# A change to a kernel

A Trainium2 kernel in raw Bass. Each change is traced through the code before it is run; then its result is given, and at the end why.

## The inputs

From the reference program:

~~~python
kernel_name = 'mk_xattn_seq_d4_seqx_r8_eb9bf3'
~~~

The reference program's inputs, by name, type and shape:

~~~text
x: float32 [8, 100, 256]
ctx_1024: float32 [8, 1444, 128]
pos_1xS: int32 [1, 100]
mask_BxS2_bk0: bool [8, 1444]
mask_BxS_ik0: int32 [8, 100]
L0_xattn_ln_q_g: float32 [256]
L0_xattn_ln_q_b: float32 [256]
L0_xattn_Wq: float32 [256, 1024]
L0_xattn_Wkv: float32 [128, 2048]
L0_xattn_Wo: float32 [1024, 256]
L0_xattn_attn_gate: float32 [1]
L0_xattn_ln_ff_g: float32 [256]
L0_xattn_ln_ff_b: float32 [256]
L0_xattn_W1: float32 [256, 1024]
L0_xattn_W2: float32 [1024, 256]
L0_xattn_ff_gate: float32 [1]
L1_xattn_ln_in_w: float32 [256]
L1_xattn_ln_post_attn_w: float32 [256]
L1_xattn_ln_post_cross_w: float32 [256]
L1_xattn_v_qkv: float32 [256, 768]
L1_xattn_l_qkv: float32 [256, 768]
L1_xattn_v_dense: float32 [256, 256]
L1_xattn_l_dense: float32 [256, 256]
L1_xattn_cq_w: float32 [256, 128]
L1_xattn_ckv_w: float32 [128, 256]
L1_xattn_cdense_w: float32 [128, 256]
L1_xattn_v_gate: float32 [256, 688]
L1_xattn_v_up: float32 [256, 688]
L1_xattn_v_down: float32 [688, 256]
L1_xattn_l_gate: float32 [256, 688]
L1_xattn_l_up: float32 [256, 688]
L1_xattn_l_down: float32 [688, 256]
L2_xattn_W_mem: float32 [256, 128]
L2_xattn_W_gate: float32 [256, 512]
L2_xattn_b_gate: float32 [256]
L2_xattn_norm_w: float32 [256]
L3_xattn_W_mem: float32 [256, 128]
L3_xattn_W_gate: float32 [256, 512]
L3_xattn_b_gate: float32 [256]
L3_xattn_norm_w: float32 [256]
~~~

## The kernel

This version passes the check below. Parts that the changes do not touch are left out, as marked.

~~~python
import numpy as np
import concourse.bass as bass
from concourse import mybir
from contextlib import ExitStack
FP32 = mybir.dt.float32
FP32R = mybir.dt.float32r
U8 = mybir.dt.uint8
I32 = mybir.dt.int32
ALU = mybir.AluOpType
ACT = mybir.ActivationFunctionType
AX = mybir.AxisListType
P = 128
# ... lines 13 to 15 left out
C = D // P
# ... lines 17 to 25 left out
CHUNKS = 12
FULL = 10
TAIL = (SK - FULL * P) // 2
assert FULL * P + 2 * TAIL == SK
def chunk_rows(c):
    return P if c < FULL else TAIL
def chunk_start(c):
    return c * P if c < FULL else FULL * P + (c - FULL) * TAIL
# ... lines 34 to 44 stand in the diff
    return 2 * n if n < HEADS // 2 else 2 * n - HEADS + 1
LEAD = 1024
def batch_counts(a):
    nu = sum(len(g) for g in a["groups"])
    ng, nt, nq = len(a["groups"]), len(a["tiles"]), len(a["q_pieces"])
# ... lines 50 to 56 stand in the diff
STARTED_BY = dict(sync=["raw_t", "raw_n", "raw_m", "q_in"],
                  vector=["t_hi", "n_hi", "bias", "q_lo", "s_neg", "nmax", "rden", "pt_lo", "o_ev"],
                  gpsimd=["t_lo", "n_lo", "qbd", "diag"],
                  scalar=["q_hi", "p_exp", "pt_hi", "rb_sb", "c_ev"],
                  tensor=["q_mm", "s_mm", "t_mm", "pv_mm", "rb_mm", "c_mm"])
def build_layers(nc, ins, out):
    ctx = ExitStack()
    with ctx:
        def sb(name, shape, dt=FP32):
            return ctx.enter_context(nc.sbuf_tensor(name, shape, dt))
        def sem(name):
            return ctx.enter_context(nc.semaphore(name))
# ... lines 69 to 75 stand in the diff
        tlo = sb("tlo", [P, 2, SK], FP32R)
        nhi = sb("nhi", [P, 2, CHUNKS, DM], FP32R)
        nlo = sb("nlo", [P, 2, CHUNKS, DM], FP32R)
        pthi = sb("pthi", [P, 3, 512], FP32R)
        ptlo = sb("ptlo", [P, 3, 512], FP32R)
# ... lines 81 to 87 stand in the diff
        eps6 = sb("eps6", [P, 1])
        vm = sb("vm", [P, T])
        cossin = sb("cossin", [P, 2, S])
        late = sb("late", [P, SK // 4])
# ... lines 92 to 100 stand in the diff
        rstat = late[0:S, P + S:P + S + 6 * HEADS].rearrange("p (j n) -> p j n", j=2)
# ... lines 102 to 115 stand in the diff
        wq = wflat[:, 0:2048].rearrange("p (c n) -> p c n", c=C)
        wo = wflat[:, 0:2048].rearrange("p (c n) -> p c n", c=8)
        w1 = wflat[:, 2048:4096].rearrange("p (c n) -> p c n", c=C)
        w2 = wflat[:, 4096:6144].rearrange("p (c n) -> p c n", c=8)
        wqkv = wflat[:, 6144:9216].rearrange("p (e c n) -> p e c n", e=2, c=C)
# ... lines 121 to 148 left out
        ctxT = xn
        rotated = work[:, 4736:5536].rearrange("p (j t) -> p j t", j=2)
# ... lines 151 to 163 left out
        A = {n: sem(n) for names in STARTED_BY.values() for n in names}
# ... lines 165 to 178 left out
        consts = sem("consts")
# ... lines 180 to 225 left out
        def wait(eng, l, name, i, j, k=0):
            eng.wait_ge(A[name], at(l, name, i, j, k))
        def carry_wait(eng, name):
            eng.sem_inc(passed[name], 1)
        def next_batch(i, j):
            return i, j + 1
        def q_batch(a, i, j):
            return (i, j + 1) if len(a["groups"]) > 1 else (i, j + 2)
        def plan(a, k, nxt, after_next=False):
            groups = a["groups"]
            if len(groups) == 1:
                return ([(a["s_slots"][j], ("s", 0, 0, j)) for j in range(3)] if nxt else []) + \
                    ([(a["q_slot"], ("q", 0))] if after_next else [])
            last = k == len(groups) - 1
            ng = 0 if last else k + 1
            items = [("s", ng, u, j) for u in range(len(groups[ng])) for j in range(3)] if nxt or not last else []
            q_items = [("q", x) for x in range(len(a["q_pieces"]))] if nxt else []
            if k == len(groups) - 2:
                items += q_items
            n = len(items)
            return [(m * a["item_slots"] // n, it) for m, it in enumerate(items)]
        def unit_index(a, g, u):
            return sum(len(x) for x in a["groups"][:g]) + u
        def unit_col(a, g, u):
            return sum(sum(x) for x in a["groups"][:g]) + sum(a["groups"][g][:u])
        def slot_of(a, g, u, j):
            odd = (g if len(a["groups"]) > 1 else j) % 2
            return 4 * odd + u
# ... lines 254 to 262 left out
        def _(sp):
# ... lines 264 to 277 left out
            def attention_loads(l, ready=None, first=False):
# ... lines 279 to 284 left out
                def load_queries(i, j):
# ... lines 286 to 297 left out
                    elif l == 1:
                        sp.dma_start(qb[:, j, 0:S], cq[:, bass.ds(b * S, S)]).then_inc(A["q_in"], 16)
# ... lines 300 to 340 left out
            sp.wait_ge(consts, 2)
# ... lines 342 to 393 left out
        def _(pe):
# ... lines 395 to 399 left out
            def bank(t, m):
                return ps[:, 4 * t + m % 4, 0:HALF]
            def half(ap, t):
                return ap[:, t * HALF:(t + 1) * HALF]
            def norm(n, centre):
                if centre:
                    for t in range(2):
                        if n == 0:
                            pe.wait_ge(load_x[t], 16)
                            pe.wait_ge(consts, 1)
# ... lines 410 to 421 stand in the diff
                    ready(t)
                    for m in range(tiles):
                        if m >= 4:
                            pe.wait_ge(ev[name], t * tiles + m - 3)
                        ops = operands(t, m)
                        rows = ops[0][0].shape[1]
                        for n, (w, v) in enumerate(ops):
                            last = pe.matmul(bank(t, m)[0:rows, :], w, v, start=n == 0, stop=n == len(ops) - 1)
                        last.then_inc(mm[name], 1)
            def gate_chunk(l, t, m):
                for n in range(4):
                    last = pe.matmul(bank(t, m), wgate[:, n, m * P:(m + 1) * P],
                                     half((x if n < 2 else mc)[:, n % 2, :], t), start=n == 0, stop=n == 3)
                last.then_inc(mm[f"g{l}"], 1)
            def attention(l):
                a = ATTS[l]
                groups, tiles, ring = a["groups"], a["tiles"], a["ring"]
                nu = sum(len(g) for g in groups)
                nq, nt, ngr = len(a["q_pieces"]), len(tiles), len(groups)
                def q_piece(i, j, xq):
                    p = j % 2
                    c0, c1 = q_cols(a, xq)
                    if xq < 3:
                        wait(pe, l, "s_neg", i, j - 1, 3 * nu - 3 + xq + 1)
# ... lines 446 to 449 left out
                    elif xq == 0:
                        wait(pe, l, "q_in", i, j, 16)
                    dst = ps[:, xq % 3, :]
                    if l == 0:
                        h0, h1 = a["q_pieces"][xq]
                        for n in range(h0, h1):
                            h = head_at(n)
                            r = DH0 * (h % 2)
                            last = pe.matmul(dst[:, (n - h0) * S:(n - h0 + 1) * S], wk0[r:r + DH0, h // 2, :],
                                             qb[r:r + DH0, p, (h // 2) * S:(h // 2 + 1) * S], start=True, stop=True)
                    elif l == 1:
                        last = pe.matmul(dst[:, 0:c1 - c0], wck, qbd1[:, c0:c1], start=True, stop=True)
# ... lines 462 to 466 left out
                def s_piece(i, j, g, u, jj):
# ... lines 468 to 475 left out
                    if n < 3:
                        if nq == 1 and n > 0:
                            wait(pe, l, "s_neg", i, j - 1, 3 * nu - 3 + n + 1)
                        else:
                            wait(pe, l, "q_lo", i, j, nq if nq == 1 else nq - 3 + n + 1)
                    else:
                        wait(pe, l, "s_neg", i, j, n - 2)
                    k0, k1 = PIECES[jj]
                    dst = ps[0:m, jj, 0:k1 - k0]
                    for r, (w, v) in enumerate([(qhi, thi), (qhi, tlo), (qlo, thi)]):
                        last = pe.matmul(dst, w[:, p, col:col + m], v[:, p, k0:k1], start=r == 0, stop=r == 2)
                    last.then_inc(A["s_mm"], 1)
                def t_tile(i, j, k, c):
                    tt = k * nt + c
                    if c == 0:
                        wait(pe, l, "p_exp", i, j, unit_index(a, k, len(groups[k]) - 1) + 1)
                    wait(pe, l, "pt_lo", i, j, tt - ring + 1)
                    dst = ps[:, 3 + tt % ring, :]
                    off = 0
                    for ch in tiles[c]:
                        kr, ks = chunk_rows(ch), chunk_start(ch)
                        for u, rows in enumerate(groups[k]):
                            src = wide[0:rows, slot_of(a, k, u, j), ks:ks + kr]
                            last = pe.transpose(dst[0:kr, off:off + rows], src, ident[0:rows, 0:rows])
                            off += rows
                    last.then_inc(A["t_mm"], 1)
                def pv_tile(i, j, k, c):
                    p = j % 2
                    tt = k * nt + c
                    if c == 0:
                        wait(pe, l, "n_lo", i, j, 1)
                        wait(pe, l, "o_ev", i, j, k)
                    wait(pe, l, "pt_lo", i, j, tt + 1)
                    w = sum(groups[k])
                    for n, ch in enumerate(tiles[c]):
                        kr = chunk_rows(ch)
                        for r, (lh, rh) in enumerate([(nhi, pthi), (nhi, ptlo), (nlo, pthi)]):
                            last = pe.matmul(ps[:, 6, 0:w], lh[0:kr, p, ch, :],
                                             rh[0:kr, tt % ring, n * w:(n + 1) * w],
# ... lines 515 to 529 stand in the diff
                    if xq == 0:
                        wait(pe, l, "o_ev", i, j, ngr)
                        wait(pe, l, "rb_sb", i, j, ngr)
                    else:
                        wait(pe, l, "c_ev", i, j, xq)
                    if l == 0:
                        for h in range(8 * xq, 8 * xq + 8):
                            r, c = DH0 * (h % 2), (h // 2 - 4 * xq) * S
                            n = next(n for n in range(HEADS) if head_at(n) == h)
                            last = pe.matmul(ps[r:r + DH0, 7, c:c + S], wv0[:, h * DH0:(h + 1) * DH0],
                                             outT[:, n * S:(n + 1) * S], start=True, stop=True)
                    elif l == 1:
                        for h in range(HEADS):
                            last = pe.matmul(ps[:, 7, 0:S], wcvh[:, h, :], outT[:, h * S:(h + 1) * S],
                                             start=h == 0, stop=h == HEADS - 1)
                    else:
                        for c in range(C):
                            last = pe.matmul(ps[:, 7, c * S:(c + 1) * S], wmemT[:, c * P:(c + 1) * P],
                                             outT[:, 0:S], start=True, stop=True)
                    last.then_inc(A["c_mm"], 1)
                def item(i, j, it):
                    if it[0] == "q":
                        q_piece(i, j, it[1])
                    else:
                        s_piece(i, j, *it[1:])
                def step(i, j, k, nxt, before=None, after_next=False):
                    last = k == ngr - 1
                    items = plan(a, k, nxt, after_next)
                    for s in range(nt + 2):
                        if s < nt:
                            t_tile(i, j, k, s)
                        for at_slot, it in items:
                            if at_slot == s:
                                item(*(q_batch(a, i, j) if it[0] == "q" else next_batch(i, j) if last else (i, j)), it)
                        if s >= 2:
                            pv_tile(i, j, k, s - 2)
                        if before is not None and s - a["c_slot"] in range(a["c_pieces"]):
                            c_piece(*before, s - a["c_slot"])
                        if s == a["rb_slot"]:
                            rb(i, j, k)
                        if ngr == 1 and not nxt and s in (1, 2):
                            if s == 1:
                                pe.wait_ge(A["c_ev"], at(l, "c_ev", B // 4, 0))
                                pe.wait_ge(A["s_neg"], done(l, "s_neg"))
# ... lines 574 to 704 left out
            for t in range(2):
# ... lines 706 to 708 left out
                for m in range(FC1):
                    rows = min(P, FF1 - m * P)
# ... lines 711 to 722 left out
                for m in range(C):
                    for n in range(2 * FC1):
                        e, c = n // FC1, n % FC1
                        rows = min(P, FF1 - c * P)
# ... lines 727 to 741 left out
        def _(act):
# ... lines 743 to 747 left out
            def bank(t, m):
                return ps[:, 4 * t + m % 4, 0:HALF]
            def tok(ap, t):
                return ap[:, :, t * HALF:(t + 1) * HALF]
            def norm(n, centre, eps):
                for t in range(2):
                    if centre:
                        act.wait_ge(centred, 2 * n + t + 1)
                        src = xc
# ... lines 757 to 759 left out
                    act.activation(tok(xn, t), tok(src, t), ACT.Square).then_inc(squared, 1)
                for t in range(2):
                    act.wait_ge(var_mm, 2 * n + t + 1)
                    act.activation(rstd[:, t * HALF:(t + 1) * HALF], bank(t, 1), ACT.Sqrt, bias=eps[:, 0:1],
                                   scale=1.0 / D)\
                       .then_inc(std_ok, 1)
            def x_ready(n, t):
                if n == 2:
                    act.wait_ge(ev["f2"], 2 * t + 2)
                elif n == 3:
                    act.wait_ge(ev["d1"], 2 * t + 2)
                elif n == 4:
# ... lines 772 to 774 left out
            def attention(l):
                a = ATTS[l]
                groups, tiles, ring = a["groups"], a["tiles"], a["ring"]
                nt, ngr = len(tiles), len(groups)
                scale = 1.0 if l < 2 else D ** -0.5
                def q_hi(i, j, xq):
                    wait(act, l, "q_mm", i, j, xq + 1)
                    c0, c1 = q_cols(a, xq)
                    act.activation(qhi[:, j % 2, c0:c1], ps[:, xq % 3, 0:c1 - c0], ACT.Copy, scale=scale)\
                       .then_inc(A["q_hi"], 1)
                def p_exp(i, j, g, u):
                    s = slot_of(a, g, u, j)
                    m = s_cols(a)
                    wait(act, l, "nmax", i, j, unit_index(a, g, u) + 1)
                    act.activation(wide[0:m, s, :], wide[0:m, s, :], ACT.Exp, bias=negmax[0:m, s:s + 1], scale=-1.0,
                                   accum_out=den[0:m, s:s + 1]).then_inc(A["p_exp"], 1)
                def pt_hi(i, j, k, c):
                    tt = k * nt + c
                    kr = chunk_rows(tiles[c][0])
                    w = sum(groups[k]) * len(tiles[c])
                    wait(act, l, "pv_mm", i, j, tt - ring + 1)
                    wait(act, l, "t_mm", i, j, tt + 1)
# ... lines 797 to 807 stand in the diff
                    if l == 0:
                        dst, w = big8[:, 4 * xq:4 * xq + 4, bass.ds(b * S, S)], 4
                    elif l == 1:
                        dst, w = cT[:, bass.ds(b * S, S)].unsqueeze(1), 1
                    else:
                        dst, w = mc[:, :, bass.ds(b * S, S)], 2
                    act.activation(dst, ps[:, 7, 0:w * S].rearrange("p (c t) -> p c t", c=w), ACT.Copy)\
                       .then_inc(A["c_ev"], 1)
                def step(i, j, k, nxt, before=None, after_next=False):
                    last = k == ngr - 1
                    items = plan(a, k, nxt, after_next)
                    bi = next_batch(i, j) if last else (i, j)
                    for s in range(nt + 2):
                        if s < nt:
                            pt_hi(i, j, k, s)
                        for at_slot, it in items:
                            if at_slot == s and it[0] == "q":
                                q_hi(*q_batch(a, i, j), it[1])
                        for at_slot, it in items:
                            if at_slot == s - a["exp_lag"] and it[0] == "s" and it[3] == 2:
                                p_exp(*bi, it[1], it[2])
                        if before is not None and s - a["c_slot"] in range(a["c_pieces"]):
                            c_out(*before, s - a["c_slot"])
                        if s == a["rb_slot"] + 1:
# ... lines 832 to 834 left out
                for u in range(len(groups[0])):
                    p_exp(0, 0, 0, u)
                if ngr == 1:
                    q_hi(0, 1, 0)
                step(0, 0, 0, True, after_next=True)
                if ngr > 1:
                    with act.Fori(0, B // 2 - 1) as i:
                        for j in range(2):
                            for k in range(1, ngr):
                                step(i, j, k, True)
                            step(i, j + 1, 0, True, before=(i, j))
                    for j in range(2):
                        for k in range(1, ngr):
# ... lines 848 to 858 left out
            act.wait_ge(consts, 1)
            norm(0, True, eps5)
            act.wait_ge(consts, 3)
# ... lines 862 to 873 left out
            for t in range(2):
                for m in range(8):
                    act.wait_ge(mm["f1"], 8 * t + m + 1)
                    act.activation(big8[:, m, t * HALF:(t + 1) * HALF], bank(t, m), ACT.Gelu).then_inc(ev["f1"], 1)
# ... lines 878 to 883 left out
            for b in range(B):
                act.wait_ge(mm["vt"], b + 1)
                act.activation(vtok[:, b, :], ps[0:S, b, 0:D], ACT.Copy).then_inc(ev["vt"], 1)
# ... lines 887 to 889 left out
            def sa_copies(i, j):
                for n in range(4):
# ... lines 892 to 894 left out
                    act.activation(ptself[:, 4 * n:4 * n + 4, :], ps[0:S, 4 + n % 2, 0:4 * S]
                                   .rearrange("p (h q) -> p h q", h=4), ACT.Copy).then_inc(sa_pt, 1)
            def sa_result(i, j):
                act.wait_ge(sa_ctt, i * 2 + (LEAD + j + 1))
                act.activation(ctxT[:, :, bass.ds((i * 2 + j) * S, S)],
                               ps[:, 7, 0:2 * S].rearrange("p (c t) -> p c t", c=C), ACT.Copy).then_inc(sa_out, 1)
# ... lines 901 to 918 left out
            for t in range(2):
                for m in range(FC1):
                    rows = min(P, FF1 - m * P)
# ... lines 922 to 936 left out
        def _(dve):
# ... lines 938 to 946 left out
            def bank(t, m):
                return ps[:, 4 * t + m % 4, 0:HALF]
# ... lines 949 to 952 left out
            def half(ap, c, t):
                return ap[:, c, t * HALF:(t + 1) * HALF]
            def norm(n, centre, g, bvec, dst=xn, experts=False):
# ... lines 956 to 963 left out
                for t in range(2):
# ... lines 965 to 967 left out
                    if experts:
# ... lines 969 to 971 left out
                        for e, re in enumerate((rv, rl)):
                            for c in range(C):
                                last = dve.scalar_tensor_tensor(xe[:, e, c, t * HALF:(t + 1) * HALF], half(src, c, t),
# ... lines 975 to 977 left out
                    for c in range(C):
                        d = half(dst, c, t)
                        last = dve.scalar_tensor_tensor(d, half(src, c, t), vcol(g, c), r, ALU.mult, ALU.mult)
# ... lines 981 to 984 left out
            def residual(name, gcol=None):
                for t in range(2):
                    for m in range(C):
                        dve.wait_ge(mm[name], 2 * t + m + 1)
                        xs = x[:, m, t * HALF:(t + 1) * HALF]
                        if gcol is None:
                            dve.tensor_tensor(xs, bank(t, m), xs, ALU.add).then_inc(ev[name], 1)
# ... lines 992 to 994 left out
            def attention(l, first=False):
                a = ATTS[l]
                groups, tiles, ring = a["groups"], a["tiles"], a["ring"]
                nu = sum(len(g) for g in groups)
                nt, ngr = len(tiles), len(groups)
                scale = 1.0 if l < 2 else D ** -0.5
                def t_hi(i, j):
                    wait(dve, l, "s_mm", i, j - 1, 0)
                    wait(dve, l, "raw_t", i, j, 16)
                    dve.tensor_copy(thi[:, j % 2, :], raw[:, 0:SK]).then_inc(A["t_hi"], 1)
                def n_hi(i, j):
                    wait(dve, l, "pv_mm", i, j - 1, 0)
                    wait(dve, l, "raw_n", i, j, 32)
                    dve.tensor_copy(nhi[:, j % 2, :, :], raw_ctx(l).rearrange("p (c d) -> p c d", c=CHUNKS)).then_inc(A["n_hi"], 1)
                def t_lo(i, j):
                    wait(dve, l, "t_hi", i, j, 1)
                    dve.tensor_tensor(tlo[:, j % 2, :], raw[:, 0:SK], thi[:, j % 2, :].bitcast(FP32), ALU.subtract)\
                       .then_inc(A["t_lo"], 1)
                def make_bias(i, j):
                    if l == 0:
                        wait(dve, l, "raw_m", i, j, 16)
                        dve.tensor_scalar(bias[:, j % 2, :], mask_u8, BIG, -BIG, ALU.mult, ALU.add)\
                           .then_inc(A["bias"], 1)
                def q_lo(i, j, xq):
                    c0, c1 = q_cols(a, xq)
                    wait(dve, l, "q_hi", i, j, xq + 1)
                    dve.scalar_tensor_tensor(qlo[:, j % 2, c0:c1], ps[:, xq % 3, 0:c1 - c0], scale,
                                             qhi[:, j % 2, c0:c1].bitcast(FP32), ALU.mult, ALU.subtract)\
                       .then_inc(A["q_lo"], 1)
                def s_neg(i, j, g, u, jj):
                    n = 3 * unit_index(a, g, u) + jj
                    s = slot_of(a, g, u, j)
# ... lines 1027 to 1030 left out
                    if jj == 0 and u == 0:
                        if n == 0 and l == 0:
                            wait(dve, l, "bias", i, j, 1)
                        wait(dve, l, "t_mm", i, j, (g - 1) * nt)
                    wait(dve, l, "s_mm", i, j, n + 1)
                    carry_wait(dve, "scores")
                    dve.tensor_tensor_reduce(out=wide[0:m, s, k0:k1], in0=ps[0:m, jj, 0:k1 - k0],
                                             in1=bias[0:m, j % 2 if l == 0 else 0, k0:k1], scale=-1.0, scalar=FMAX,
                                             op0=ALU.add, op1=ALU.min, accum_out=negmin3[0:m, s, jj:jj + 1])\
                       .then_inc(A["s_neg"], 1)
                def nmax(i, j, g, u):
                    s = slot_of(a, g, u, j)
# ... lines 1043 to 1053 stand in the diff
                    w = sum(groups[k]) * len(tiles[c])
                    wait(dve, l, "pt_hi", i, j, tt + 1)
# ... lines 1056 to 1069 stand in the diff
                    items = plan(a, k, nxt, after_next)
                    bi = next_batch(i, j) if last else (i, j)
                    nb = next_batch(i, j)
                    for s in range(nt + 2):
                        if s < nt and ngr == 1:
                            pt_lo(i, j, k, s)
                        for at_slot, it in items:
                            if at_slot == s:
                                if it[0] == "q":
                                    q_lo(*q_batch(a, i, j), it[1])
                                else:
                                    s_neg(*bi, *it[1:])
                                    if it[3] == 2:
# ... lines 1083 to 1091 stand in the diff
                            if k == 1 and s == 3:
                                n_hi(*nb)
                            if k == 1 and s == 6:
                                make_bias(*nb)
                        if ngr == 1 and s == a["n_slot"] and nxt:
                            n_hi(*nb)
# ... lines 1098 to 1106 stand in the diff
                    if ngr == 1:
                        t_lo(0, 0)
                if first:
                    return
                make_bias(0, 0)
                for xq in range(len(a["q_pieces"])):
                    q_lo(0, 0, xq)
                for u in range(len(groups[0])):
                    for jj in range(3):
                        s_neg(0, 0, 0, u, jj)
                    nmax(0, 0, 0, u)
                n_hi(0, 0)
                if ngr == 1:
# ... lines 1120 to 1127 stand in the diff
                            step(i, j, k, True, True)
                for j in range(2):
                    for k in range(ngr):
                        step(B // 2 - 1, j, k, j == 0)
# ... lines 1132 to 1139 left out
            for t in range(2):
                for m in range(4):
# ... lines 1142 to 1144 left out
                    cos4 = cossin[:, 0, :].unsqueeze(1).to_broadcast([P, 4, S])
                    sin4 = cossin[:, 1, :].unsqueeze(1).to_broadcast([P, 4, S])
# ... lines 1147 to 1149 left out
                    dve.tensor_tensor(r4, bank(t, m).rearrange("p (b s) -> p b s", s=S), sin4, ALU.mult).then_inc(rt_s, 1)
                    dve.tensor_tensor(q4, q4, cos4, ALU.mult).then_inc(rope, 1)
# ... lines 1152 to 1154 left out
            def sa_soft(i, j):
                s_ = sself[:, j % 2, :, :]
                smax = rstat[:, j % 2, 0:HEADS]
                for n in range(4):
# ... lines 1159 to 1161 left out
                    dve.tensor_tensor(s_[:, 4 * n:4 * n + 4, :],
                                      ps[0:S, n, 0:4 * S].rearrange("p (h q) -> p h q", h=4),
                                      causal.unsqueeze(1).to_broadcast([S, 4, S]), ALU.add).then_inc(sa_m, 1)
# ... lines 1165 to 1167 left out
                dve.tensor_tensor(s_, s_, smax.unsqueeze(2).to_broadcast([S, HEADS, S]), ALU.subtract).then_inc(sa_sub, 1)
            def sa_norm(i, j):
# ... lines 1170 to 1173 left out
                dve.reciprocal(srec, ssum).then_inc(sa_den, 1)
# ... lines 1175 to 1177 left out
                dve.tensor_tensor(ctok.rearrange("p (h d) -> p h d", h=HEADS),
                                  ps[0:S, 6, 0:D].rearrange("p (h d) -> p h d", h=HEADS),
                                  srec.unsqueeze(2).to_broadcast([S, HEADS, HD1]), ALU.mult).then_inc(sa_ct, 1)
# ... lines 1181 to 1188 left out
            for t in range(2):
                dve.wait_ge(sa_out, LEAD + 4 * t + 4)
                dve.tensor_tensor(tok(xe[:, 0, :, :], t), tok(ctxT, t), both(vm[:, t * HALF:(t + 1) * HALF]), ALU.mult)\
# ... lines 1192 to 1199 left out
            for t in range(2):
                for m in range(FC1):
                    n = t * FC1 + m
                    rows = min(P, FF1 - m * P)
# ... lines 1204 to 1207 left out
                    dve.tensor_tensor(hgu[0:rows, :], ps[0:rows, 4 * t + (2 * m + 1) % 4, 0:HALF],
                                      gsilu[0:rows, m % 2, :], ALU.mult).then_inc(gu_h, 1)
                for m in range(C):
                    dve.wait_ge(mm["dn"], 2 * t + m + 1)
                    xs = x[:, m, t * HALF:(t + 1) * HALF]
                    dve.tensor_tensor(xs, bank(t, m), xs, ALU.add).then_inc(ev["dn"], 1)
            for l in (2, 3):
# ... lines 1215 to 1218 left out
                for t in range(2):
                    for m in range(C):
# ... lines 1221 to 1223 left out
                        chain(dve.tensor_tensor(gs, gs, mc[:, m, t * HALF:(t + 1) * HALF], ALU.mult))
# ... lines 1225 to 1228 left out
        @block.gpsimd
        def _(pool):
            for n in STARTED_BY["gpsimd"]:
                pool.sem_inc(A[n], LEAD)
# ... lines 1233 to 1239 stand in the diff
            pool.memset(vm[:, :], 0.0).then_inc(consts, 1)
            pool.wait_ge(load_consts, 16 * 8)
            pool.tensor_copy(pos_f, pos_i).then_inc(pos_ok, 1)
            pool.wait_ge(pos_ok, 1)
            pool.tensor_scalar(pos_neg, pos_f, 0.0, float(S), ALU.is_lt, ALU.mult).then_inc(pos_ok, 1)
# ... lines 1245 to 1252 left out
            pool.tensor_tensor(vm[:, :].rearrange("p (b s) -> p b s", b=B)[:, :, 0:S - 1],
                               tt_one[:, :, 0:S - 1], tt_one[:, :, 1:S], ALU.mult).then_inc(consts, 1)
            def tok(ap, t):
                return ap[:, :, t * HALF:(t + 1) * HALF]
            def attention(l, first=False):
                a = ATTS[l]
                groups = a["groups"]
                ngr = len(groups)
                def t_lo(i, j):
                    wait(pool, l, "t_hi", i, j, 1)
                    pool.tensor_tensor(tlo[:, j % 2, :], raw[:, 0:SK], thi[:, j % 2, :].bitcast(FP32), ALU.subtract)\
                        .then_inc(A["t_lo"], 1)
                def n_lo(i, j):
                    wait(pool, l, "n_hi", i, j, 1)
                    pool.tensor_tensor(nlo[:, j % 2, :, :], raw_ctx(l).rearrange("p (c d) -> p c d", c=CHUNKS),
                                       nhi[:, j % 2, :, :].bitcast(FP32), ALU.subtract).then_inc(A["n_lo"], 1)
                def make_qbd(i, j):
                    if l == 1:
                        wait(pool, l, "q_mm", i, j, 0)
                        wait(pool, l, "q_in", i, j, 16)
                        pool.tensor_tensor(qbd1.rearrange("p (h q) -> p h q", h=HEADS),
# ... lines 1274 to 1298 stand in the diff
                    t_lo(0, 0)
                if first:
                    return
                make_qbd(0, 0)
# ... lines 1303 to 1310 stand in the diff
                            step(i, j, k, True)
                for j in range(2):
                    for k in range(ngr):
                        step(B // 2 - 1, j, k, j == 0)
            attention(0)
            def make_kbd(i, j):
# ... lines 1317 to 1319 left out
                for c in range(C):
                    ins_ = pool.tensor_tensor(kbd[:, j, 8 * c:8 * c + 8, :],
                                              qk[:, 2 + c, now].unsqueeze(1).to_broadcast([P, 8, S]),
                                              hmask8[:, :].unsqueeze(2).to_broadcast([P, 8, S]), ALU.mult)
                ins_.then_inc(sa_kbd, 1)
# ... lines 1325 to 1328 left out
            for t in range(2):
                pool.wait_ge(xe_v, 2 + t + 1)
                pool.tensor_tensor(tok(xe[:, 1, :, :], t), tok(ctxT, t), tok(xe[:, 0, :, :], t), ALU.subtract)\
# ... lines 1332 to 1340 left out
            for t in range(2):
                if t == 1:
                    pool.wait_ge(mm["dn"], 2)
                for m in range(FC1):
                    n = t * FC1 + m
                    rows = min(P, FF1 - m * P)
                    pool.wait_ge(gu_h, n + 1)
                    pool.tensor_tensor(hexp[0:rows, 0, m, :], hgu[0:rows, :], vm[0:rows, t * HALF:(t + 1) * HALF],
                                       ALU.mult).then_inc(gu_v, 1)
                    pool.wait_ge(gu_v, n + 1)
                    pool.tensor_tensor(hexp[0:rows, 1, m, :], hgu[0:rows, :], hexp[0:rows, 0, m, :],
                                       ALU.subtract).then_inc(ev["gu"], 1)
# ... lines 1353 to 1363 left out
def _constants():
# ... lines 1365 to 1371 left out
    return dict(
        ident=np.eye(P, dtype=f), rot=rot, postab=np.concatenate([np.cos(ang), np.sin(ang) * sign], 1).astype(f),
# ... lines 1374 to 1413 left out
~~~

## The check

Each version is built for the chip and then run in the instruction-level simulator with its race detector on. The run must end, and the outputs must be finite and agree with the reference within bounds. A version can fail by a data race, a semaphore race, a deadlock, NaN or inf, wrong values, a read of memory that it has not written, or a refusal by the build. The simulator fills memory that was never written with NaN and refuses most reads of bytes that still belong to an earlier tile.

## Change 1, to the kernel above

~~~diff
--- before.py
+++ after.py
@@ -34,11 +34,11 @@
 PIECES = [(0, 512), (512, 1024), (1024, SK)]
 WIDE = dict(groups=[[128] * 4, [128] * 3, [128] * 3, [128, 128, 64]],
             q_pieces=[(0, 3), (3, 6), (6, 8), (8, 11), (11, 14), (14, 16)],
-            tiles=[[c] for c in range(CHUNKS)], ring=3, item_slots=8, c_slot=3, rb_slot=8,
-            exp_lag=1, rden_lag=2)
+            tiles=[[c] for c in range(CHUNKS)], ring=3, item_slots=8, c_slot=3, rb_slot=10,
+            exp_lag=1, rden_slot=1)
 NARROW = dict(groups=[[S]], q_pieces=[(0, 1)],
-              tiles=[[0, 1, 2, 3], [4, 5, 6, 7], [8, 9], [10, 11]], ring=2, c_slot=1, rb_slot=3,
-              exp_lag=2, rden_lag=4, s_slots=(0, 0, 1), q_slot=3, n_slot=1, t_slot=2)
+              tiles=[[0, 1, 2, 3], [4, 5, 6, 7], [8, 9], [10, 11]], ring=2, c_slot=1, rb_slot=5,
+              exp_lag=2, rden_slot=0, s_slots=(0, 0, 1), q_slot=3, n_slot=1, t_slot=2)
 ATTS = [dict(WIDE, kind=0, c_pieces=2), dict(WIDE, kind=1, c_pieces=1),
         dict(NARROW, kind=2, c_pieces=1), dict(NARROW, kind=3, c_pieces=1)]
 def head_at(n):
@@ -50,7 +50,7 @@
     return dict(raw_t=16, raw_n=32, raw_m=16 if a["kind"] == 0 else 0, q_in=16,
                 t_hi=1, n_hi=1, t_lo=1, n_lo=1, bias=1 if a["kind"] == 0 else 0,
                 qbd=1 if a["kind"] == 1 else 0, q_mm=nq, q_hi=nq, q_lo=nq,
-                s_mm=3 * nu, s_neg=3 * nu, nmax=nu, p_exp=nu, rden=nu, diag=nu,
+                s_mm=3 * nu, s_neg=3 * nu, nmax=nu, p_exp=nu, rden=3 * ng, diag=ng,
                 t_mm=ng * nt, pt_hi=ng * nt, pt_lo=ng * nt, pv_mm=ng * nt,
                 rb_mm=ng, rb_sb=ng, o_ev=ng, c_mm=a["c_pieces"], c_ev=a["c_pieces"])
 COUNTS = [batch_counts(a) for a in ATTS]
@@ -69,7 +69,7 @@
         x = sb("x", [P, C, T])
         big = sb("big", [P, 8 * T])
         wide = sb("wide", [P, 7, SK])
-        work = sb("work", [P, 9160])
+        work = sb("work", [P, 8384])
         qhi = sb("qhi", [P, 2, 1664], FP32R)
         qlo = sb("qlo", [P, 2, 1664], FP32R)
         thi = sb("thi", [P, 2, SK], FP32R)
@@ -81,7 +81,9 @@
         watt = sb("watt", [P, 2304])
         vec = sb("vec", [P, 24])
         ident = sb("ident", [P, P])
-        ones = sb("ones", [P, P])
+        ones_r = sb("ones_r", [P, P], FP32R)
+        diag_hi = sb("diag_hi", [P, 4, P], FP32R)
+        diag_lo = sb("diag_lo", [P, 4, P], FP32R)
         hmask8 = sb("hmask8", [P, 8])
         hmask16 = sb("hmask16", [P, HEADS])
         eps5 = sb("eps5", [P, 1])
@@ -92,9 +94,9 @@
         tgate = sb("tgate", [P, 2])
         negmin3 = sb("negmin3", [P, 7, 3])
         negmax = sb("negmax", [P, 7])
-        den = sb("den", [P, 7])
-        rdn = sb("rdn", [P, 7])
+        rdn_hi = sb("rdn_hi", [P, 7], FP32R)
         ps = ctx.enter_context(nc.psum_tensor("ps", [P, 8, 512], FP32))
+        ones = ones_r[:, :].bitcast(FP32)
         mask_u8 = late[:, :].bitcast(U8)
         rot = late[:, 0:P]
         causal = late[0:S, P:P + S]
@@ -102,14 +104,14 @@
         raw = work[:, 0:1536]
         outT = work[:, 1536:3136]
         bias = work[:, 3136:6024].rearrange("p (j k) -> p j k", j=2)
-        rbc = work[:, 6024:7048].rearrange("p (j k) -> p j k", j=2)
-        diag = work[:, 7048:7560].rearrange("p (j k) -> p j k", j=4)
-        qb = work[:, 7560:9160].rearrange("p (j k) -> p j k", j=2)
+        rbc = work[:, 6024:6536]
+        den, rdn, rdn_lo = (work[:, 8136 + 7 * n:8143 + 7 * n] for n in range(3))
+        qb = work[:, 6536:8136].rearrange("p (j k) -> p j k", j=2)
         raw_narrow = wide[:, 5:7, :].rearrange("p u k -> p (u k)")[:, 0:1536]
         xe = work[:, 1536:4736].rearrange("p (e c t) -> p e c t", e=2, c=C)
         xn = work[:, 4736:6336].rearrange("p (c t) -> p c t", c=C)
-        xc = work[:, 6336:7936].rearrange("p (c t) -> p c t", c=C)
-        rstd = work[:, 7936:8736]
+        xc = work[:, 1536:3136].rearrange("p (c t) -> p c t", c=C)
+        rstd = work[:, 7136:7936]
         rmask = work[:, 6336:7136].rearrange("p (e t) -> p e t", e=2)
         vtok = work[0:S, 6336:8384].rearrange("p (b d) -> p b d", b=B)
         wflat = wide[:, :, :].rearrange("p u k -> p (u k)")
@@ -410,12 +412,12 @@
                         else:
                             pe.wait_ge(ev["o0"], 2 * t + 2)
                         for c in range(C):
-                            last = pe.matmul(bank(t, 0), ones[:, :], half(x[:, c, :], t), start=c == 0, stop=c == C - 1)
+                            last = pe.matmul(bank(t, 0), ones, half(x[:, c, :], t), start=c == 0, stop=c == C - 1)
                         last.then_inc(mean_mm, 1)
                 for t in range(2):
                     pe.wait_ge(squared, 2 * n + t + 1)
                     for c in range(C):
-                        last = pe.matmul(bank(t, 1), ones[:, :], half(xn[:, c, :], t), start=c == 0, stop=c == C - 1)
+                        last = pe.matmul(bank(t, 1), ones, half(xn[:, c, :], t), start=c == 0, stop=c == C - 1)
                     last.then_inc(var_mm, 1)
             def dense(name, tiles, operands, ready):
                 for t in range(2):
@@ -515,15 +517,16 @@
                                              start=ch == 0 and r == 0, stop=ch == CHUNKS - 1 and r == 2)
                     last.then_inc(A["pv_mm"], 1)
                 def rb(i, j, k):
-                    wait(pe, l, "diag", i, j, unit_index(a, k, len(groups[k]) - 1) + 1)
+                    wait(pe, l, "diag", i, j, k + 1)
                     if k == 0:
                         wait(pe, l, "c_ev", i, j, 0)
                     else:
                         wait(pe, l, "rb_sb", i, j, k)
                     off = 0
                     for u, rows in enumerate(groups[k]):
-                        last = pe.matmul(ps[:, 7, off:off + rows], ones[0:rows, :], diag[0:rows, u, 0:rows],
-                                         start=True, stop=True)
+                        for r, d in enumerate((diag_hi, diag_lo)):
+                            last = pe.matmul(ps[:, 7, off:off + rows], ones_r[0:rows, :], d[0:rows, u, 0:rows],
+                                             start=r == 0, stop=r == 1)
                         off += rows
                     last.then_inc(A["rb_mm"], 1)
                 def c_piece(i, j, xq):
@@ -797,11 +800,10 @@
                     act.activation(pthi[0:kr, tt % ring, 0:w], ps[0:kr, 3 + tt % ring, 0:w], ACT.Copy)\
                        .then_inc(A["pt_hi"], 1)
                 def rb_out(i, j, k):
-                    g_par = (k if ngr > 1 else j) % 2
                     w = sum(groups[k])
-                    wait(act, l, "o_ev", i, j, k - 1)
+                    wait(act, l, "o_ev", i, j, k)
                     wait(act, l, "rb_mm", i, j, k + 1)
-                    act.activation(rbc[:, g_par, 0:w], ps[:, 7, 0:w], ACT.Copy).then_inc(A["rb_sb"], 1)
+                    act.activation(rbc[:, 0:w], ps[:, 7, 0:w], ACT.Copy).then_inc(A["rb_sb"], 1)
                 def c_out(i, j, xq):
                     b = i * 2 + j
                     wait(act, l, "c_mm", i, j, xq + 1)
@@ -1043,11 +1045,21 @@
                     m = s_cols(a)
                     wait(dve, l, "s_neg", i, j, 3 * unit_index(a, g, u) + 3)
                     dve.tensor_reduce(negmax[0:m, s:s + 1], negmin3[0:m, s, :], AX.X, ALU.min).then_inc(A["nmax"], 1)
-                def rden(i, j, g, u):
-                    s = slot_of(a, g, u, j)
+                def rden(i, j, g, part):
+                    s = slot_of(a, g, 0, j)
                     m = s_cols(a)
-                    wait(dve, l, "p_exp", i, j, unit_index(a, g, u) + 1)
-                    dve.reciprocal(rdn[0:m, s:s + 1], den[0:m, s:s + 1]).then_inc(A["rden"], 1)
+                    e = s + len(groups[g])
+                    if part == 0:
+                        wait(dve, l, "p_exp", i, j, unit_index(a, g, len(groups[g]) - 1) + 1)
+                        ins_ = dve.reciprocal(rdn[0:m, s:e], den[0:m, s:e])
+                    elif part == 1:
+                        wait(dve, l, "rden", i, j, 3 * g + 1)
+                        ins_ = dve.tensor_copy(rdn_hi[0:m, s:e], rdn[0:m, s:e])
+                    else:
+                        wait(dve, l, "rden", i, j, 3 * g + 2)
+                        ins_ = dve.tensor_tensor(rdn_lo[0:m, s:e], rdn[0:m, s:e], rdn_hi[0:m, s:e].bitcast(FP32),
+                                                 ALU.subtract)
+                    ins_.then_inc(A["rden"], 1)
                 def pt_lo(i, j, k, c):
                     tt = k * nt + c
                     kr = chunk_rows(tiles[c][0])
@@ -1056,14 +1068,13 @@
                     dve.tensor_tensor(ptlo[0:kr, tt % ring, 0:w], ps[0:kr, 3 + tt % ring, 0:w],
                                       pthi[0:kr, tt % ring, 0:w].bitcast(FP32), ALU.subtract).then_inc(A["pt_lo"], 1)
                 def o_ev(i, j, k):
-                    g_par = (k if ngr > 1 else j) % 2
                     w = sum(groups[k])
                     c0 = unit_col(a, k, 0)
                     if k == 0:
                         wait(dve, l, "c_mm", i, j, 0)
                     wait(dve, l, "rb_sb", i, j, k + 1)
                     wait(dve, l, "pv_mm", i, j, (k + 1) * nt)
-                    dve.tensor_tensor(outT[:, c0:c0 + w], ps[:, 6, 0:w], rbc[:, g_par, 0:w], ALU.mult)\
+                    dve.tensor_tensor(outT[:, c0:c0 + w], ps[:, 6, 0:w], rbc[:, 0:w], ALU.mult)\
                        .then_inc(A["o_ev"], 1)
                 def step(i, j, k, nxt, after_next=False):
                     last = k == ngr - 1
@@ -1083,9 +1094,8 @@
                                         nmax(*bi, it[1], it[2])
                         if s < nt and ngr > 1:
                             pt_lo(i, j, k, s)
-                        for at_slot, it in items:
-                            if at_slot == s - a["rden_lag"] and it[0] == "s" and it[3] == 2:
-                                rden(*bi, it[1], it[2])
+                        if s - a["rden_slot"] in range(3):
+                            rden(i, j, k, s - a["rden_slot"])
                         if nxt and ngr > 1:
                             if k == 0 and s == 3:
                                 t_hi(*nb)
@@ -1098,9 +1108,6 @@
                         if ngr == 1 and s == a["t_slot"] and after_next:
                             t_hi(i, j + 2)
                             t_lo(i, j + 2)
-                    for at_slot, it in items:
-                        if at_slot > nt + 1 - a["rden_lag"] and it[0] == "s" and it[3] == 2:
-                            rden(*bi, it[1], it[2])
                     o_ev(i, j, k)
                 if first or l == 0:
                     t_hi(0, 0)
@@ -1120,8 +1127,6 @@
                     q_lo(0, 1, 0)
                     t_hi(0, 1)
                     t_lo(0, 1)
-                for u in range(len(groups[0])):
-                    rden(0, 0, 0, u)
                 with dve.Fori(0, B // 2 - 1) as i:
                     for j in range(2):
                         for k in range(ngr):
@@ -1233,7 +1238,7 @@
             pool.sem_inc(sa_kbd, LEAD)
             pool.memset(eps5[:, :], 1e-5)
             pool.memset(eps6[:, :], 1e-6)
-            pool.memset(ones[:, :], 1.0).then_inc(consts, 1)
+            pool.memset(ones, 1.0).then_inc(consts, 1)
             pool.memset(raw, 0.0)
             for q in (qhi, qlo):
                 pool.memset(q[:, :, HEADS * S:].bitcast(FP32), 0.0)
@@ -1274,25 +1279,25 @@
                                            qb[:, j % 2, 0:S].unsqueeze(1).to_broadcast([P, HEADS, S]),
                                            hmask16[:, :].unsqueeze(2).to_broadcast([P, HEADS, S]), ALU.mult)\
                             .then_inc(A["qbd"], 1)
-                def make_diag(i, j, g, u):
-                    s = slot_of(a, g, u, j)
+                def make_diag(i, j, g):
+                    s = slot_of(a, g, 0, j)
                     m = s_cols(a)
-                    if u == 0:
-                        wait(pool, l, "rb_mm", i, j, g)
-                    wait(pool, l, "rden", i, j, unit_index(a, g, u) + 1)
-                    pool.tensor_tensor(diag[0:m, u, 0:m], ident[0:m, 0:m], rdn[0:m, s:s + 1].to_broadcast([m, m]),
-                                       ALU.mult).then_inc(A["diag"], 1)
+                    nu = len(groups[g])
+                    wait(pool, l, "rb_mm", i, j, g)
+                    wait(pool, l, "rden", i, j, 3 * g + 3)
+                    eye = ident[0:m, 0:m].unsqueeze(1).to_broadcast([m, nu, m])
+                    pool.tensor_tensor(diag_hi[0:m, 0:nu, 0:m], eye, rdn_hi[0:m, s:s + nu].bitcast(FP32)
+                                       .unsqueeze(2).to_broadcast([m, nu, m]), ALU.mult)
+                    pool.tensor_tensor(diag_lo[0:m, 0:nu, 0:m], eye, rdn_lo[0:m, s:s + nu]
+                                       .unsqueeze(2).to_broadcast([m, nu, m]), ALU.mult).then_inc(A["diag"], 1)
                 def step(i, j, k, nxt):
-                    last = k == ngr - 1
+                    make_diag(i, j, k)
                     if nxt and k == 0 and ngr > 1:
                         t_lo(*next_batch(i, j))
                     if nxt and ngr == 1:
                         n_lo(*next_batch(i, j))
                     if nxt and k == 1:
                         make_qbd(*next_batch(i, j))
-                    for _, it in plan(a, k, nxt):
-                        if it[0] == "s" and it[3] == 2:
-                            make_diag(*(next_batch(i, j) if last else (i, j)), it[1], it[2])
                     if nxt and k == 1:
                         n_lo(*next_batch(i, j))
                 if first or l == 0:
@@ -1303,8 +1308,6 @@
                 if l > 0:
                     pool.memset(bias[:, 0, :], 0.0).then_inc(bias_zero, 1)
                 n_lo(0, 0)
-                for u in range(len(groups[0])):
-                    make_diag(0, 0, 0, u)
                 with pool.Fori(0, B // 2 - 1) as i:
                     for j in range(2):
                         for k in range(ngr):
~~~

### Trace

1. The diff, hunk by hunk.
- Config: `rb_slot` goes 8→10 (wide) and 3→5 (narrow); `rden_lag` becomes `rden_slot` 1 / 0.
- `batch_counts`: `rden=3 * ng`, `diag=ng`.
- Allocation: `work` 9160→8384; new `ones_r`, `diag_hi`, `diag_lo`, `rdn_hi`; `den` and `rdn` become slices of `work`, joined by `rdn_lo`.
- Views: one `rbc`; `qb`, `xc` and `rstd` move.
- PE: `ones` in norm; `rb` waits `diag` k+1 and issues hi/lo pairs into bank 7.
- ACT: `rb_out` waits `o_ev` k and writes the single `rbc`.
- DVE: three-part `rden` at slots of the current step; the tail and prologue calls are removed; `o_ev` reads the single `rbc`.
- Pool: memset of `ones`; group-wide `make_diag` at the start of each step, prologue calls removed.

2. Space. `bias` is 2·SK = 2888 words, so SK = 1444. `rstd` and `xe` give T = 800, C = 2; the wide groups sum to 1600 = HEADS·S, so S = 100. DM = 128, from 1536 = 12·128. The allocation lines are all printed. In words: 1600 + 6400 + 10108 + 8384 + 6656 + 5776 + 6144 + 3072 + 2304 + 24 + 128 + 128 + 1024 + 8 + 16 + 2 + 800 + 200 + 361 + 2 + 21 + 7 + 7 = 53172 words, or 212688 bytes. The Trainium skill's SBUF page gives about 208 KiB usable on trn2, i.e. 212992. That leaves at most a few hundred bytes; rounding each tensor up to 32 bytes would add 144. It fits, narrowly.

3. Layout in `work`. `raw` 0:1536, `outT` 1536:3136, `bias` 3136:6024, `rbc` 6024:6536, `qb` 6536:8136, `den` 8136:8143, `rdn` 8143:8150, `rdn_lo` 8150:8157, end 8384. The views live inside attention are disjoint. Does `xc` at 1536:3136 hit `xn` 4736:6336 or `rstd` 7136:7936? No. `rmask` ends at 7136, where `rstd` starts. `vtok` ends at 8384, exactly the tensor's end, and covers `den`; self-attention and cross-attention are separate phases, though the loader's gates are in omitted lines.

4. Does every matmul operand have a writer? `ones_r` is filled through `ones`, its FP32 bitcast, with `pool.memset(ones, 1.0)`; the q padding is filled the same way, and 1.0 needs no rounding. `diag_hi` and `diag_lo` are written by Pool as FP32R outputs, as `tlo` is. `rdn_hi` is a DVE copy into FP32R. Pool touches SBUF only. `rb` accumulates with `start=r == 0` on disjoint column ranges, each pair finished before the next starts, so a later clear of bank 7's bits destroys no open sum.

5. `rden` values. For group g the parts wait `p_exp` through the group's last unit, then 3g+1, then 3g+2, and raise the count to 3g+3. Group 0: 1, 2, 3; group 3: 10, 11, 12 = 3·4. Pool waits 3g+3. Slots: g=0 uses 0:4, g=1 uses 4:7, g=2 uses 0:3, g=3 uses 4:7. Can `p_exp` of group 2, issued in step 1, overwrite `den[:,0:3]` before `rden(0)` reads it? It waits `nmax` of group 2, which DVE issues after `rden(0)` part 1, and that part waited for part 0's completion. This closes. Group 3 to the next batch's group 0 changes parity.

6. `diag` and `rbc` reuse. `make_diag(g)` waits `rb_mm` g, so PE has finished the previous pair. Its first instruction has no increment; the second's completion needs every Q7 core, and each core serves its own partitions in order, so PE sees both after k+1. `rb_out(k)` waits `o_ev` k, so the previous read of `rbc` is complete. For wide groups no cycle appears: DVE does `rden` at slots 1–3, Pool then makes the diagonals, PE does `rb` at slot 10, ACT does `rb_out` at slot 11, within `range(14)`. DVE issues `o_ev` after the loop.

7. The same slots for NARROW. Four `tiles` give nt = 4, so `for s in range(nt + 2)` runs s = 0..5.
- PE: `if s == a["rb_slot"]` matches at s = 5, the last trip, so `rb(i, j, k)` is issued.
- DVE: `s - 0 in range(3)` matches at 0, 1, 2, so `rden` counts to 3.
- ACT: `if s == a["rb_slot"] + 1:` needs s = 6. The trips are 0, 1, 2, 3, 4, 5, so none matches. Before the change it needed 4 and matched.

8. Could `rb_out` be issued elsewhere on ACT? Lines 832–834 are left out between that `if` and the prologue's `for u in range(len(groups[0])): p_exp(0, 0, 0, u)`. They must hold the body of the `if` and the prologue's `q_hi(0, 0, xq)` calls, since PE's `s_piece` needs `q_lo`, which needs `q_hi`, and the first printed `q_hi` for narrow is batch 1. A body line plus a two-line loop fills the three. The diff's only ACT hunk is inside `rb_out`; it adds no call after the loop. No narrow `rb_out` can be seen anywhere.

9. Consequence in layer 2, batch (0,0), k=0. ACT's `rb_out` alone carries `.then_inc(A["rb_sb"], 1)` in the printed code. DVE's `o_ev(0, 0, 0)` executes `wait(dve, l, "rb_sb", i, j, k + 1)`, one above the layer's base. Nothing raises it, so DVE stops. PE then stops too: `pv_tile` of the next batch waits `o_ev`, and `c_piece` waits `o_ev` and `rb_sb` for ngr = 1. ACT's `c_out` waits `c_mm`, which PE cannot post. There is no other exit from these waits.

10. Remaining places. The removed DVE tail and prologue `rden` calls are replaced by the in-step calls for every group, and the Pool calls likewise. For narrow, `make_diag` heads the Pool step before `n_lo`; it needs `rden` 3, which DVE posts at slots 0–2 once `p_exp` is done, and needs nothing from that `n_lo`. No second cycle appears.

11. Weighing. Layers 0 and 1 look ordered, and SBUF fits by a small margin. The certain fault on every schedule is the narrow `rb_slot` of 5, which puts ACT's copy at slot 6 outside a six-slot loop, so `rb_sb` never rises in layer 2. The forecast is a hang. What remains uncertain is the tight space total and the three omitted ACT lines.

Verdict before the run: it deadlocks (chance of passing: 6 in 100).

### Result

The version deadlocked.

~~~text
DeadlockException: Deadlock detected!
simulate(): machine quiescent with 7 timeline(s) still parked — deadlock:
  The program has branches, so an instruction said to be still to come may never run.
  Core 0: DVE is stuck at I-15533 (EventSemaphore, just before kernel.py:1077): rb_sb (Sem120) is 1088 and must be >= 1089. Everything found on this core that adds to it has run; ACT I-11255 (Activation, kernel.py:806) is the last in program order.
  Core 0: SP is stuck at I-309 (EventSemaphore, just before kernel.py:285): t_lo (Sem113) is 1043 and must be >= 1044. DVE I-15518 (TensorTensor, kernel.py:1013) adds 1 on each pass of its loop, and DVE is stuck in that loop at I-15533; 5 more instructions would add to it.
  Core 0: PL is stuck at I-16423 (TensorTensor, kernel.py:1289): rden (Sem110) is 1219 and must be >= 1222. DVE I-15475 (Reciprocal, kernel.py:1054) adds 1 on each pass of its loop, and DVE is stuck in that loop at I-15533; 23 more instructions would add to it.
  Core 0: PE is stuck at I-7687 (EventSemaphore, just before kernel.py:550): o_ev (Sem112) is 1088 and must be >= 1089. DVE I-15534 (TensorTensor, kernel.py:1077) would add 1, but comes 1 instruction after I-15533, where DVE is stuck; 7 more instructions would add to it.
  Core 0: ACT is stuck at I-16615 (FusedRegOps, just before kernel.py:816): c_mm (Sem127) is 1048 and must be >= 1049. PE I-7689 (Matmult, kernel.py:550) would add 1, but comes 2 instructions after I-7687, where PE is stuck; 11 more instructions would add to it.
~~~

## Trying a fix

Step 7 found it: the narrow `rb_slot=5` puts `rb_out` at slot 6 of 0..5. DVE's `o_ev` hence waits for `rb_sb` 1089 against 1088. A repair can give ACT a slot; 4 does so and keeps the step one slot later than before the change.

~~~diff
--- before.py
+++ after.py
@@ -38,5 +38,5 @@
             exp_lag=1, rden_slot=1)
 NARROW = dict(groups=[[S]], q_pieces=[(0, 1)],
-              tiles=[[0, 1, 2, 3], [4, 5, 6, 7], [8, 9], [10, 11]], ring=2, c_slot=1, rb_slot=5,
+              tiles=[[0, 1, 2, 3], [4, 5, 6, 7], [8, 9], [10, 11]], ring=2, c_slot=1, rb_slot=4,
               exp_lag=2, rden_slot=0, s_slots=(0, 0, 1), q_slot=3, n_slot=1, t_slot=2)
 ATTS = [dict(WIDE, kind=0, c_pieces=2), dict(WIDE, kind=1, c_pieces=1),
~~~

PE issues `rb` at slot 4 and ACT `rb_out` at slot 5, the last trip. DVE posts the three `rden` counts by slot 2 and Pool then posts `diag`; neither waits for that `rb`, so no cycle forms. No count or space total changes. The wide slots 10 and 11 fit 0..13. The remaining risk is an overlap in the moved `rstd` view after layer 1, which the hang hid. A pass is likely. Chance of passing: 82 in 100.

The patched version passed the check.

The run confirms that with `rb_slot=4` each narrow step is complete and that the hang hid no further fault that this check finds; the patched version was not run on a chip. The patch cures the fault by restoring the missing instruction, and the only waits that it adds are the two that `rb_out` itself holds. The call of `rb_out` under ACT's test stands in left-out lines, so the try rested on them; the pass bears it out. It gives up one of the two slots by which the change moved the narrow `rb`. The wide value of 10 stays, and no other printed slot needs mending.

## Why change 1 failed

The deciding rule comes from the code: where nothing after the loop issues the work instead, a slot selected by equality must lie inside the loop that tests it, and so must a slot derived from it by `+ 1`. Before the change the narrow `rb_slot` was 3, which left room for both tests. The largest value that six trips allow is 4. A chip would hang as well: the increment is absent from the instruction stream, and the Trainium skill's page on debugging hangs lists unsatisfiable semaphore waits as a cause.

The trace in hindsight. The forecast of a deadlock was right, by the real cause. Step 7 decided it by running the six trips on PE, DVE and ACT, and step 9 named the very wait at which DVE parked; both hold.

Step 8 rested on left-out lines. The message bears out its conclusion, since no adder of `rb_sb` that was found remained to run. The failing version built and ran into layer 2, which settles the space doubt of step 2. The patched version keeps the same layout, diagonals and `rbc` reuse and met no fault in the check, so nothing there contradicts the closures in steps 3 to 6.

To carry over. When a change moves a slot constant in a software-pipelined schedule, evaluate every test derived from it on each engine, offsets such as `+ 1` included, against the loop's trip count for each configuration. The wide schedule has fourteen trips and the narrow one six.
